# A change to a kernel

A Trainium2 kernel in raw Bass. Each change is traced through the code before it is run; then its result is given, and at the end why.

## The inputs

From the reference program:

~~~python
kernel_name = 'mk_decoder_preln_d1_seqx_r4_d31f13'
~~~

The reference program's inputs, by name, type and shape:

~~~text
x: float32 [4, 512, 256]
ctx_1024: float32 [4, 1024, 256]
L0_attn_Wq: float32 [256, 1024]
L0_attn_bq: float32 [1024]
L0_attn_Wkv: float32 [256, 256]
L0_attn_bkv: float32 [256]
L0_attn_Wo: float32 [1024, 256]
L0_xattn_norm_w: float32 [256]
L0_xattn_norm_b: float32 [256]
L0_xattn_norm1_w: float32 [256]
L0_xattn_norm1_b: float32 [256]
L0_xattn_Wq: float32 [256, 256]
L0_xattn_bq: float32 [256]
L0_xattn_Wk: float32 [256, 256]
L0_xattn_bk: float32 [256]
L0_xattn_Wv: float32 [256, 256]
L0_xattn_bv: float32 [256]
L0_xattn_Wo: float32 [256, 256]
L0_xattn_bo: float32 [256]
L0_ffn_w_router: float32 [256, 64]
L0_ffn_b_router: float32 [64]
L0_ffn_we_gate: float32 [64, 256, 128]
L0_ffn_we_up: float32 [64, 256, 128]
L0_ffn_we_down: float32 [64, 128, 256]
L0_ffn_ws_gate: float32 [256, 128]
L0_ffn_ws_up: float32 [256, 128]
L0_ffn_ws_down: float32 [128, 256]
~~~

## The kernel

This version passes the check below. Parts that the changes do not touch are left out, as marked.

~~~python
import concourse.bass as bass
from concourse import mybir
from contextlib import ExitStack
F32 = mybir.dt.float32
F32R = mybir.dt.float32r
BF16 = mybir.dt.bfloat16
I32 = mybir.dt.int32
U32 = mybir.dt.uint32
ALU = mybir.AluOpType
ACT = mybir.ActivationFunctionType
AX = mybir.AxisListType
P = 128
B, T, D = 4, 512, 256
NT, DC = T // P, D // P
H, HD = 8, 128
S, XH, XE = 1024, 16, 16
SC = S // P
HG, NG = 4, 4
W = P // HG
E, F, K = 64, 128, 8
GR = 8
EPS = 1e-5
SELF_SCALE = float(HD) ** -0.5
CROSS_SCALE = float(XE) ** -0.5
ROUTED = 2.5
NEG = -1e30
REGION = B * T + P
TILES = B * T * K // P + E
P_AT = [P * i * (i + 1) // 2 for i in range(NT)]
PT_AT = [0, 512, 896, 1152]
TRI = P * NT * (NT + 1) // 2
BANK = 512
NORMS = 5
BLOCKS = 4
RING = 4
SLOTS = 4
AHEAD = 7
FIELDS = 4
ROWS_IN = E * REGION + P
ROWS_OUT = TILES * P
FFN_LOADS = 5
CROSS_LOADS = 8 + 2 * DC + 3 * HG
FIRST_MAX_UNIT = 4
HALF = K // 2
N_CONST = 8
class Signal:
    def __init__(self, sem, per_batch, step=1):
        self.sem, self.per_batch, self.step = sem, per_batch, step
    def value(self, b, k):
        return b * (self.per_batch * self.step) + k * self.step
def build(nc, a, out):
    ctx = ExitStack()
    with ctx:
        def sb(name, shape, dt=F32):
            return ctx.enter_context(nc.sbuf_tensor(name, shape, dt))
        def sem(name):
            return ctx.enter_context(nc.semaphore(name))
        def signal(name, per_batch, step=1):
            return Signal(sem(name), per_batch, step)
        X = sb("residual", [P, B * NT, D])
# ... lines 61 to 78 left out
        C = sb("context", [P, SC, D])
# ... lines 80 to 96 left out
        VX = sb("cross_v", [P, SC, XH, XE + 1])
# ... lines 98 to 103 left out
        KS = [sb(f"k_stack{i}", [P, HG, S], F32R) for i in range(2)]
        QS = [sb(f"q_stack{i}", [P, HG, T], F32R) for i in range(2)]
        MP = sb("max_halves", [P, 2, NT, HG])
        MX = sb("max_columns", [P, NT, HG, W])
        PX = [sb(f"cross_probs{i}", [P, 2, T]) for i in range(2)]
        q_whole = sb("q_whole", [P, T])
        QR = [sb(f"q_rows{i}", [P, XE, W]) for i in range(2)]
        OR = sb("out_rows", [P, XE, W])
        RG = sb("cross_row_inv", [P, XE])
        xn = sb("normed", [P, NT, D])
        xnT = sb("normed_t", [P, DC, T])
        QT = [sb(f"q_t{i}", [P, T]) for i in range(2)]
        KT = sb("k_t", [P, T])
        V = sb("v", [P, NT, HD])
        PR = [sb(f"probs{i}", [P, TRI]) for i in range(2)]
        PT = sb("probs_t", [P, TRI])
        wide = sb("wide", [P, H * T])
        OT = wide[:].rearrange("p (h t) -> p h t", h=H)
        CT = wide[:, 0:DC * S].rearrange("p (c s) -> p c s", c=DC)
        O = wide[:, DC * S:DC * S + NT * D].rearrange("p (i d) -> p i d", i=NT)
# ... lines 124 to 135 left out
        region1 = sb("region1", [P, E])
# ... lines 137 to 139 left out
        def in_probs(which, n, inner):
            return PR[which][:, n * NT * E:(n + 1) * NT * E].rearrange(inner, i=NT, g=GR)
        SCR = in_probs(0, 0, "p (i g e) -> p i (g e)")
        SWB = in_probs(0, 1, "p (i g e) -> p i (g e)")
        SRT = in_probs(0, 2, "p (i g e) -> p i g e")
        CMP = in_probs(0, 3, "p (i g e) -> p i g e")
        CMQ = in_probs(0, 4, "p (i g e) -> p i g e")
        SEL = in_probs(1, 0, "p (i g e) -> p i (g e)")
        GS = sb("group_scores", [P, NT, GR])
        TOP = sb("top_scores", [P, NT, K])
        SEL16 = sb("selected16", [P, NT, E], BF16)
        WSUM = sb("weight_sum", [P, NT])
        CNT = sb("expert_counts", [P, E])
        def beside(col, n):
            return PR[1][:, NT * E + col:NT * E + col + n]
        BASE = beside(7 * E, E)
        V8 = sb("slots_sorted", [P, NT, K])
        IDXB = sb("batch_slots", [P, NT, K], U32)
        SLOT1 = sb("token_slots_1", [P, B * NT, K])
        IDX = sb("token_results", [P, B * NT, K], U32)
        WTS = sb("token_weights", [P, B * NT, K])
        ZERO = beside(8 * E, D)
        TF = beside(2 * E, E)
        TI = beside(3 * E, E).bitcast(I32)
        CUM = beside(4 * E, E)
        NEED = beside(5 * E, E).bitcast(I32)
        DD = BASE
        COUNT_I = beside(6 * E, E).bitcast(I32)
        IND = beside(0, 2 * E).rearrange("p (h e) -> p h e", h=2)
        TE = sb("tile_expert", [P, 2])
        TX = sb("tile_excess", [P, 2])
        TBF = sb("tile_fields_f", [P, 2, FIELDS])
        TB = sb("tile_fields", [P, 2, FIELDS], I32)
        TROW = PT[0:1, 0:2 * P * FIELDS].bitcast(I32)
        w_ring = wide[:, 0:RING * 3 * D].rearrange("p (s n) -> p s n", s=RING)
        SG = [wide[:, 3072 + i * F:3072 + (i + 1) * F] for i in range(2)]
        HH = [wide[:, 3328 + i * F:3328 + (i + 1) * F] for i in range(2)]
        HT = [wide[:, 3584 + i * P:3584 + (i + 1) * P] for i in range(2)]
        XS = [PX[0][:].rearrange("p a t -> p (a t)")[:, i * D:(i + 1) * D] for i in range(SLOTS)]
        XT = [PX[1][:].rearrange("p a t -> p (a t)")[:, i * D:(i + 1) * D] for i in range(SLOTS)]
        OS = [QR[i // 2][:].rearrange("p m w -> p (m w)")[:, (i % 2) * D:(i % 2 + 1) * D] for i in range(SLOTS)]
        G = [C[:, j, :] for j in range(K)]
        EQ = QR[0][:].rearrange("p m w -> p (m w)").rearrange("p (j e) -> p j e", e=E)
        s_gate = q_whole[:]
        s_hid = OR[:].rearrange("p m w -> p (m w)")
        rows_in = nc.dram_tensor("rows_in", (ROWS_IN, D), F32, kind="Internal").ap()
        rows_out = nc.dram_tensor("rows_out", (ROWS_OUT, D), F32, kind="Internal").ap()
        table = nc.dram_tensor("tile_rows", (2 * P, FIELDS), I32, kind="Internal").ap()
        PS = ctx.enter_context(nc.psum_tensor("psum", [P, 8 * BANK], F32))
        def bank(n, lo=0, hi=BANK):
            return PS[:, n * BANK + lo:n * BANK + hi]
        S_PS = [bank(3, 384, 512), bank(4, 0, 256), bank(3, 0, 384), bank(2)]
        T_PS = [bank(5), bank(6, 0, 384), bank(1, 0, 256), bank(6, 384, 512)]
# ... lines 193 to 253 left out
        s_zero = sem("zero_rows_ready")
# ... lines 255 to 262 left out
        s_ix = signal("slots_ready", 1)
        s_scat = signal("rows_scattered", NT * K, 16)
        e_ld = [sem(f"tile_loaded{i}") for i in range(SLOTS)]
        e_st = [sem(f"tile_stored{i}") for i in range(SLOTS)]
        e_T = sem("tile_transposed")
        e_XT = sem("tile_t_ready")
        e_GU = sem("gate_up_ready")
        e_SG = sem("silu_ready")
        e_H = sem("hidden_ready")
        e_HP = sem("hidden_transposed")
        e_HT = sem("hidden_t_ready")
        e_D = sem("down_ready")
        e_O = sem("tile_out_ready")
        w_dma = [sem(f"weights_landing{i}") for i in range(2)]
        w_ready = sem("weights_ready")
        s_tab = sem("table_made")
        s_tabc = sem("table_step")
        s_idx = sem("result_row_step")
        s_tabd = sem("table_stored")
        s_tabl = sem("table_loaded")
        s_tabn = sem("table_zero_tile")
# ... lines 284 to 288 left out
        def _(sp):
# ... lines 290 to 293 left out
            sp.dma_start(peT[:], a["position_t"]).then_inc(ld_small, 16)
            sp.dma_start(bq[:], a["L0_attn_bq"].rearrange("(h p) -> p h", p=P), allow_slow_non_contiguous=True).then_inc(ld_small, 16)
            sp.dma_start(bkv[:], a["L0_attn_bkv"].rearrange("(h p) -> p h", p=P), allow_slow_non_contiguous=True).then_inc(ld_small, 16)
            sp.dma_start(wo[:], a["L0_attn_Wo"].rearrange("(h p) n -> p h n", p=P)).then_inc(ld_wo, 16)
            for i in range(1, B):
                sp.dma_start(X[:, i * NT:(i + 1) * NT, :], xv[i]).then_inc(ld_x[i], 16)
            def stack(b, g):
                sp.wait_ge(s_lo.sem, s_lo.value(b, 3 * g + 3))
                for j in range(HG):
                    done = s_stack[g % 2][j].sem
                    for t, (kp, qp) in enumerate(((k_hi, q_hi), (k_lo, q_hi), (k_hi, q_lo), (k_lo, q_lo))):
                        rows, head = slice(W * t, W * t + W), slice(W * j, W * j + W)
                        sp.dma_start(KS[g % 2][rows, j, :].bitcast(F32), kp[head, :].bitcast(F32)).then_inc(done, 16)
                        sp.dma_start(QS[g % 2][rows, j, :].bitcast(F32), qp[head, :].bitcast(F32)).then_inc(done, 16)
            def stack_max(b, g):
                sp.wait_ge(s_mh.sem, s_mh.value(b, g + 1))
                for j in range(HG):
                    sp.dma_start(QS[g % 2][XE:XE + 1, j, :].bitcast(F32),
                                 m_hi[W * j + XE:W * j + XE + 1, :].bitcast(F32)).then_inc(s_aug.sem, 16)
                sp.wait_ge(s_ml.sem, s_ml.value(b, g + 1))
                for j in range(HG):
                    sp.dma_start(QS[g % 2][2 * W + XE:2 * W + XE + 1, j, :].bitcast(F32),
                                 m_lo[W * j + XE:W * j + XE + 1, :].bitcast(F32)).then_inc(s_aug.sem, 16)
# ... lines 317 to 329 left out
            for j in range(HG):
                for b_g, v in ((bq_g, a["L0_xattn_bq"]), (bk_g, a["L0_xattn_bk"])):
                    sp.dma_start(b_g[W * j:W * j + XE, :], v.rearrange("(g j e) -> j e g", j=HG, e=XE)[j],
                                 allow_slow_non_contiguous=True).then_inc(ld_cross, 16)
                sp.dma_start(bk_g[W * j + XE:W * j + XE + 1, :], ones4[j:j + 1, :]).then_inc(ld_cross, 16)
            sp.dma_start(wr[:], a["L0_ffn_w_router"].rearrange("(c p) n -> p c n", p=P)).then_inc(ld_ffn, 16)
# ... lines 336 to 339 left out
            with sp.Fori(0, B) as b:
                stack(b, 0)
                for g in range(NG):
                    stack_max(b, g)
                    if g + 1 < NG:
                        stack(b, g + 1)
            sp.wait_ge(s_tab, 1)
            sp.dma_start(table.rearrange("(h p) f -> p h f", h=2), TB[:]).then_inc(s_tabd, 16)
            sp.wait_ge(s_tabd, 16)
            sp.dma_start(TROW, table.rearrange("(o t) f -> o (t f)", o=1)).then_inc(s_tabl, 16)
            sp.wait_ge(s_tabl, 16)
            sp.dma_start(rows_in[E * REGION:ROWS_IN, :], ZERO).then_inc(s_zero, 16)
            sp.wait_ge(s_zero, 16)
            sp.wait_ge(s_scat.sem, s_scat.value(B, 1))
            def field(t, f, top):
                return sp.value_load(TROW[0:1, bass.ds(t * FIELDS + f, 1)], min_val=0, max_val=top)
            def load_tile(t, slot, freed):
                row = field(t, 0, E * REGION)
                expert = field(t, 3, E)
                if freed is not None:
                    sp.wait_ge(e_T, freed)
                sp.wait_ge(w_ready, expert)
                sp.dma_start(XS[slot], rows_in[bass.ds(row, P), :]).then_inc(e_ld[slot], 16)
            def store_tile(t, slot):
                sp.wait_ge(e_O, t + 3)
                sp.dma_start(rows_out[bass.ds(t * P, P), :], OS[slot]).then_inc(e_st[slot], 16)
            for t in range(AHEAD):
                load_tile(t, t % SLOTS, t - SLOTS + 1 if t >= SLOTS else None)
            with sp.Fori(0, TILES // SLOTS) as n:
                for u in range(SLOTS):
                    load_tile(n * SLOTS + u + AHEAD, (u + AHEAD) % SLOTS, n * SLOTS + u + AHEAD - SLOTS + 1)
                    store_tile(n * SLOTS + u, u)
            ov = out.rearrange("b (i p) d -> (b i) p d", p=P)
            with sp.Fori(0, B * NT) as t:
                sp.wait_ge(s_fin, t + 1)
# ... lines 375 to 377 left out
        def _(pool):
# ... lines 379 to 387 left out
            nc.gpsimd.memset(MX[:], 0.0).then_inc(s_vones, 1)
            pool.wait_ge(s_const0, 2)
            nc.gpsimd.affine_select(out=ident[:], in_=ident[:], compare_op=ALU.not_equal, fill=1.0,
                                    base=0, pattern=[[-1, P]], channel_multiplier=1).then_inc(s_const, 1)
# ... lines 392 to 395 left out
            nc.gpsimd.memset(before16[:], 1.0).then_inc(s_const0, 1)
            nc.gpsimd.iota(region_i, pattern=[[REGION, E]], base=1, channel_multiplier=0).then_inc(s_const0, 1)
            nc.gpsimd.iota(tile_i[:], pattern=[[P, 2]], base=0, channel_multiplier=1).then_inc(s_const0, 1)
            pool.wait_ge(s_const, 3)
            nc.gpsimd.tensor_copy(ident16[:], ident[:]).then_inc(s_const, 1)
            pool.wait_ge(s_const0, 6)
            nc.gpsimd.affine_select(out=lower8[:], in_=lower8[:], compare_op=ALU.is_gt, fill=0.0,
                                    base=0, pattern=[[1, GR], [-1, GR]], channel_multiplier=0).then_inc(s_const, 1)
            nc.gpsimd.affine_select(out=before16[:], in_=before16[:], compare_op=ALU.is_gt, fill=0.0,
                                    base=0, pattern=[[1, P]], channel_multiplier=-1).then_inc(s_const, 1)
            nc.gpsimd.tensor_copy(region1[:], region_i).then_inc(s_const, 1)
            nc.gpsimd.tensor_copy(tile_no[:], tile_i[:]).then_inc(s_const0, 1)
            nc.gpsimd.memset(CNT[:], 0.0).then_inc(s_const0, 1)
            pool.dma_start(table[0:P, 0:2], tile_i[:]).then_inc(s_scat.sem, 16)
            with pool.Fori(0, B) as b:
                pool.wait_ge(s_var.sem, s_var.value(b, 1))
                nc.gpsimd.tensor_tensor(rstd[:, 0:NT], vep[:, 0:NT], mhalf[:, 0:NT], ALU.pow).then_inc(s_rstd.sem, 1)
                pool.wait_ge(s_cvar.sem, s_cvar.value(b, 1))
                nc.gpsimd.tensor_tensor(c_rstd[:], c_vep[:], mhalf[:], ALU.pow).then_inc(s_crstd.sem, 1)
                pool.wait_ge(s_crstd.sem, s_crstd.value(b, 1))
                nc.gpsimd.tensor_tensor(pool_scratch[:], mhalf[:, 0:1], mhalf[:, 0:1], ALU.mult)
                for i in range(SC):
# ... lines 418 to 420 left out
                for n in range(1, NORMS):
                    pool.wait_ge(s_var.sem, s_var.value(b, n + 1))
                    nc.gpsimd.tensor_tensor(rstd[:, 0:NT], vep[:, 0:NT], mhalf[:, 0:NT], ALU.pow).then_inc(s_rstd.sem, 1)
                pool.wait_ge(s_ix.sem, s_ix.value(b, 1))
                nc.gpsimd.tensor_tensor(pool_scratch2[:], mhalf[:, 0:1], mhalf[:, 0:1], ALU.mult)
                for i in range(NT):
                    for j in range(K):
                        nc.gpsimd.indirect_dma_start(
                            out=rows_in, out_offset=bass.IndirectOffsetOnAxis(ap=IDXB[:, i, j:j + 1], axis=0),
                            in_=xr[:, i, :], in_offset=None).then_inc(s_scat.sem, 16)
            gate, up, down = a["L0_ffn_we_gate"], a["L0_ffn_we_up"], a["L0_ffn_we_down"]
            pool.wait_ge(s_tab, 1)
            pool.wait_ge(s_scat.sem, s_scat.value(B, 1))
            def load_expert(e, slot, parity):
                w = w_ring[:, slot, 0:4 * F].rearrange("p (c n) -> p c n", c=DC)
                last_row = pool.value_load(COUNT_I[0:1, bass.ds(e, 1)], min_val=0, max_val=B * T)
                pool.dma_start(w[:, :, 0:F], gate[e].rearrange("(c p) n -> p c n", p=P)).then_inc(w_dma[parity], 16)
                pool.dma_start(w[:, :, F:2 * F], up[e].rearrange("(c p) n -> p c n", p=P)).then_inc(w_dma[parity], 16)
                pool.dma_start(w_ring[:, slot, 4 * F:4 * F + D], down[e]).then_inc(w_dma[parity], 16)
                pool.dma_start(rows_in[bass.ds(e * REGION + last_row, P), :], ZERO).then_inc(w_dma[parity], 16)
            def landed(parity, value):
                pool.wait_ge(w_dma[parity], value)
                nc.gpsimd.sem_inc(w_ready, 1)
            for e in range(RING):
                load_expert(e, e, e % 2)
                if e:
                    landed((e - 1) % 2, 64 * ((e - 1) // 2 + 1))
            with pool.Fori(1, E // RING) as n:
                for u in range(RING):
                    need = pool.value_load(NEED[0:1, bass.ds(n * RING + u - RING, 1)], min_val=1, max_val=TILES + 1)
                    pool.wait_ge(e_D, need)
                    load_expert(n * RING + u, u, u % 2)
                    landed((u + 1) % 2, n * (64 * RING // 2) + 64 * ((u + 1) // 2))
            landed((E - 1) % 2, 64 * E // 2)
            for i in range(SLOTS):
                pool.wait_ge(e_st[i], 16 * (TILES // SLOTS + 1))
            nc.gpsimd.sem_inc(g_use, K)
            pool.wait_ge(s_idx, 4 * B * NT)
            with pool.Fori(0, B) as n:
                pool.wait_ge(g_use, n * (NT * K) + K)
                nc.gpsimd.tensor_copy(IDXB[:].rearrange("p i j -> p (i j)"),
                                      IDX[:, bass.ds(n * NT, NT), :].rearrange("p i j -> p (i j)")).then_inc(s_tabn, 1)
                pool.wait_ge(s_tabn, n + 1)
                for i in range(NT):
                    for j in range(K):
                        if j % HALF == 0:
                            at = 2 * i + j // HALF
                            pool.wait_ge(g_use, n * (NT * K) + i * K + j + HALF)
                            nc.gpsimd.tensor_tensor(carry[:, at:at + 1], mhalf[:, 0:1], mhalf[:, 0:1], ALU.mult)
                        nc.gpsimd.indirect_dma_start(
                            out=G[j], out_offset=None, in_=rows_out,
                            in_offset=bass.IndirectOffsetOnAxis(ap=IDXB[:, i, j:j + 1], axis=0)).then_inc(g_ld[j], 16)
        @block.scalar
        def _(act):
            act.wait_ge(ld_small, 48)
            act.wait_ge(ld_cross, CROSS_LOADS * 16)
            context = a["ctx_1024"].rearrange("b (i p) d -> b p i d", p=P)
            with act.Fori(0, B) as b:
                act.wait_ge(s_batch, b + 1)
                act.dma_start(C[:], context[b]).then_inc(ld_ctx.sem, 16)
                act.wait_ge(s_kv.sem, s_kv.value(b, 1))
                nc.scalar.copy(V[:].rearrange("p i d -> p (i d)"), bank(1)).then_inc(s_kva.sem, 1)
                def probs_t(h):
                    act.wait_ge(s_t.sem, s_t.value(b, h + 1))
                    if h:
                        act.wait_ge(s_pv.sem, s_pv.value(b, h))
                    for j in (1, 2, 3):
                        n = T - P * j
                        last = nc.scalar.copy(PT[:, PT_AT[j]:PT_AT[j] + n], T_PS[j])
                    last.then_inc(s_pta.sem, 1)
                def attn_t(h):
                    act.wait_ge(s_pv.sem, s_pv.value(b, h + 1))
                    nc.scalar.activation(OT[:, h, :], bank(7), ACT.Identity, bias=bkv[:, 1:2]).then_inc(s_oe.sem, 1)
# ... lines 494 to 514 left out
                def high_parts(g):
# ... lines 516 to 519 left out
                    for half in range(2):
                        act.wait_ge(s_pk[half].sem, s_pk[half].value(b, g + 1))
                        nc.scalar.activation(k_hi[:, half * T:(half + 1) * T], bank(half), ACT.Identity,
                                             bias=bk_g[:, g:g + 1]).then_inc(s_hi.sem, 1)
                    act.wait_ge(s_pq.sem, s_pq.value(b, g + 1))
                    nc.scalar.activation(q_hi[:], bank(7), ACT.Identity, bias=bq_g[:, g:g + 1]).then_inc(s_hi.sem, 1)
                    if g:
                        act.wait_ge(s_qr.sem, s_qr.value(b, g))
                    nc.scalar.activation(q_whole[:], bank(7), ACT.Identity, bias=bq_g[:, g:g + 1]).then_inc(s_qw.sem, 1)
                def max_high(g):
                    act.wait_ge(s_mT.sem, s_mT.value(b, g + 1))
                    if g:
                        act.wait_ge(s_aug.sem, s_aug.value(b, g))
                    nc.scalar.mul(m_hi[:], bank(2), -1.0).then_inc(s_mh.sem, 1)
                act.wait_ge(s_scat.sem, s_scat.value(b, 1))
                high_parts(0)
                for g in range(NG):
# ... lines 537 to 539 left out
                    for u in range(SC * 2):
                        n = g * SC * 2 + u
                        act.wait_ge(s_st.sem, s_st.value(b, n + 1))
                        if n >= 2:
                            act.wait_ge(s_pvx.sem, s_pvx.value(b, n - 1))
                        pair = PS[:, (2 + 2 * (u % 2)) * BANK:(4 + 2 * (u % 2)) * BANK]
                        nc.scalar.activation(PX[u % 2][:].rearrange("p j l -> p (j l)"), pair, ACT.Exp,
                                             scale=CROSS_SCALE).then_inc(s_ex.sem, 1)
                act.wait_ge(s_lg.sem, s_lg.value(b, 1))
                nc.scalar.activation(SCR.rearrange("p i e -> p (i e)"), bank(0, 0, NT * E), ACT.Exp,
                                     scale=-1.0).then_inc(s_ez.sem, 1)
                act.wait_ge(s_gu.sem, s_gu.value(b, 1))
                nc.scalar.activation(s_gate, bank(2), ACT.Silu).then_inc(s_sg.sem, 1)
            for i in range(SLOTS):
                nc.scalar.sem_inc(e_st[i], 16)
            nc.scalar.sem_inc(e_O, 2)
            with act.Fori(0, TILES // SLOTS) as n:
                for u in range(SLOTS):
                    t = n * SLOTS + u
                    act.wait_ge(e_GU, t + 1)
                    nc.scalar.activation(SG[u % 2], bank(2 + u % 2, 0, F), ACT.Silu).then_inc(e_SG, 1)
                    act.wait_ge(e_HP, t + 1)
                    nc.scalar.copy(HT[u % 2], bank(4 + u % 2, 0, P)).then_inc(e_HT, 1)
                    act.wait_ge(e_D, t + 2)
                    act.wait_ge(e_st[u], n * 16 + 16)
                    nc.scalar.copy(OS[u], bank(6 + u % 2, 0, D)).then_inc(e_O, 1)
        @block.vector
        def _(dve):
            dve.wait_ge(s_const, N_CONST)
            dve.wait_ge(ld_small, 48)
# ... lines 570 to 576 left out
            with dve.Fori(0, B) as b:
                n_links = [0]
                def link(ins):
                    n_links[0] += 1
                    ins.then_inc(s_dve.sem, 1)
                def linked():
                    dve.wait_ge(s_dve.sem, s_dve.value(b, n_links[0]))
                def settle():
                    linked()
                    link(nc.vector.memset(scratch[:], 0.0))
# ... lines 587 to 601 left out
                def x_row(i):
                    return X[:, b * NT + i, :]
                def xn_row(i):
                    return xn[:, i, :]
# ... lines 606 to 618 left out
                def q_t(h):
                    dve.wait_ge(s_q.sem, s_q.value(b, h + 1))
                    if h >= 2:
                        dve.wait_ge(s_s.sem, s_s.value(b, h - 1))
                    nc.vector.scalar_tensor_tensor(QT[h % 2][:], bank(0), bq[:, h:h + 1], peT[:],
                                                   ALU.add, ALU.add).then_inc(s_qe.sem, 1)
                def probs_t(h):
                    dve.wait_ge(s_t.sem, s_t.value(b, h + 1))
                    if h:
                        dve.wait_ge(s_pv.sem, s_pv.value(b, h))
                    nc.vector.tensor_copy(PT[:, 0:T], T_PS[0]).then_inc(s_ptd.sem, 1)
# ... lines 630 to 657 left out
                def affine(first, w, bias):
                    for c in range(DC):
                        last = nc.vector.tensor_scalar(xnT[:, c, :], bank(first + c), w[:, c:c + 1], bias[:, c:c + 1],
                                                       ALU.mult, ALU.add)
                    last.then_inc(s_xnTe.sem, 1)
# ... lines 663 to 671 left out
                def low_parts(g):
                    for half in range(2):
                        dve.wait_ge(s_hi.sem, s_hi.value(b, 3 * g + half + 1))
                        cols = slice(half * T, (half + 1) * T)
                        nc.vector.scalar_tensor_tensor(k_lo[:, cols], bank(half), bk_g[:, g:g + 1],
                                                       k_hi[:, cols].bitcast(F32), ALU.add, ALU.subtract).then_inc(s_lo.sem, 1)
                    dve.wait_ge(s_qw.sem, s_qw.value(b, g + 1))
                    nc.vector.tensor_tensor(q_lo[:], q_whole[:], q_hi[:].bitcast(F32), ALU.subtract).then_inc(s_lo.sem, 1)
                    if g >= 2:
                        dve.wait_ge(s_o.sem, s_o.value(b, g - 1))
                    nc.vector.transpose(QR[g % 2][:], q_whole[:].rearrange("p (q m) -> p m q", m=XE)).then_inc(s_qr.sem, 1)
                def maxima(g, n):
                    j, i, half = n // (2 * NT), n // 2 % NT, n % 2
                    k = g * 2 * NT * HG + n
                    dve.wait_ge(s_p1.sem, s_p1.value(b, k + 1))
                    nc.vector.tensor_reduce(MP[:, half, i, j:j + 1], bank(k % 2), AX.X, ALU.max).then_inc(s_p1d.sem, 1)
                def max_columns(g):
                    dve.wait_ge(s_p1d.sem, s_p1d.value(b, (g + 1) * 2 * NT * HG))
                    if g:
                        dve.wait_ge(s_mT.sem, s_mT.value(b, g))
                    nc.vector.tensor_tensor(MX[:, :, :, XE], MP[:, 0], MP[:, 1], ALU.max).then_inc(s_mx.sem, 1)
                def max_low(g):
                    dve.wait_ge(s_mh.sem, s_mh.value(b, g + 1))
                    nc.vector.scalar_tensor_tensor(m_lo[:], bank(2), -1.0, m_hi[:].bitcast(F32),
                                                   ALU.mult, ALU.subtract).then_inc(s_ml.sem, 1)
                def out_rows(g):
                    dve.wait_ge(s_pvx.sem, s_pvx.value(b, (g + 1) * SC * 2))
                    nc.vector.transpose(OR[:], bank(6).rearrange("p (q m) -> p m q", m=XE)).then_inc(s_or.sem, 1)
                    dve.wait_ge(s_or.sem, s_or.value(b, g + 1))
                    link(nc.vector.reciprocal(RG[:], OR[:, :, XE]))
                    linked()
                    mine = O[:, g, :].rearrange("p (m e) -> p m e", e=XE)
                    link(nc.vector.tensor_tensor(mine, OR[:, :, 0:XE],
                                                 RG[:].unsqueeze(2).to_broadcast([P, XE, XE]), ALU.mult))
                    linked()
                    nc.vector.tensor_tensor(mine, mine, QR[g % 2][:, :, 0:XE], ALU.add).then_inc(s_o.sem, 1)
# ... lines 708 to 740 left out
                def each(ap):
                    return ap.rearrange("p i e -> p (i e)")
                def over_tiles(row):
                    return row.unsqueeze(1).to_broadcast([P, NT, E])
# ... lines 745 to 802 left out
                for i in range(NT):
                    link(nc.vector.max(V8[:, i, :], SWB[:, i, :]))
                linked()
                link(nc.vector.tensor_copy(SLOT1[:, bass.ds(b * NT, NT), :], V8[:]))
                nc.vector.tensor_scalar(IDXB[:], V8[:], -1.0, None, ALU.add).then_inc(s_ix.sem, 1)
                for i in range(NT):
                    linked()
# ... lines 810 to 815 left out
                dve.wait_ge(s_sg.sem, s_sg.value(b, 1))
                nc.vector.tensor_tensor(s_hid, s_gate, bank(3), ALU.mult).then_inc(s_sh.sem, 1)
                dve.wait_ge(s_sd.sem, s_sd.value(b, 1))
                for i in range(NT):
# ... lines 820 to 824 left out
            steps = [0]
            def then(ins):
                ins.then_inc(s_tabc, 1)
                steps[0] += 1
                dve.wait_ge(s_tabc, steps[0])
            then(nc.vector.tensor_scalar(TI, CNT[:], float(P - 1), None, ALU.add))
            then(nc.vector.tensor_scalar(TI, TI, 7, None, ALU.logical_shift_right))
            then(nc.vector.tensor_copy(TF, TI))
            then(nc.vector.memset(ZERO, 0.0))
            then(nc.vector.memset(IND[:, 0, :], 1.0))
            then(nc.vector.tensor_tensor_scan(CUM, IND[:, 0, :], TF, 0.0, ALU.mult, ALU.add))
            then(nc.vector.tensor_scalar(NEED, CUM, 1.0, None, ALU.add))
            then(nc.vector.tensor_copy(COUNT_I, CNT[:]))
# ... lines 838 to 850 left out
            then(nc.vector.tensor_copy(TB[:], TBF[:]))
            then(nc.vector.tensor_scalar(TB[:, :, 2], TB[:, :, 2], RING - 1, None, ALU.bitwise_and))
            nc.vector.sem_inc(s_tab, 1)
            with dve.Fori(0, B * NT) as t:
                nc.vector.tensor_tensor(EQ, SLOT1[:, t, :].unsqueeze(2).to_broadcast([P, K, E]),
                                        region1[:].unsqueeze(1).to_broadcast([P, K, E]), ALU.is_ge).then_inc(s_idx, 1)
                dve.wait_ge(s_idx, t * 4 + 1)
                nc.vector.tensor_tensor(EQ, EQ, DD.unsqueeze(1).to_broadcast([P, K, E]), ALU.mult).then_inc(s_idx, 1)
                dve.wait_ge(s_idx, t * 4 + 2)
                nc.vector.tensor_reduce(V8[:, 0, :], EQ, AX.X, ALU.add).then_inc(s_idx, 1)
                dve.wait_ge(s_idx, t * 4 + 3)
                nc.vector.scalar_tensor_tensor(IDX[:, t, :], SLOT1[:, t, :], -1.0, V8[:, 0, :], ALU.add, ALU.add).then_inc(s_idx, 1)
                dve.wait_ge(s_idx, t * 4 + 4)
            def tile_t(t, u):
                dve.wait_ge(e_T, t + 1)
                nc.vector.tensor_copy(XT[u % SLOTS], bank(u % 2, 0, D)).then_inc(e_XT, 1)
            nc.vector.sem_inc(e_H, 1)
            for t in range(3):
                tile_t(t, t)
            with dve.Fori(0, TILES // SLOTS) as n:
                for u in range(SLOTS):
                    t = n * SLOTS + u
                    dve.wait_ge(e_SG, t + 1)
                    nc.vector.tensor_tensor(HH[u % 2], SG[u % 2], bank(2 + u % 2, F, 2 * F), ALU.mult).then_inc(e_H, 1)
                    tile_t(t + 3, u + 3)
            with dve.Fori(0, B * NT) as t:
                for j in range(K):
                    dve.wait_ge(g_ld[j], t * 16 + 16)
                    dve.wait_ge(g_use, t * K + K + j)
                    last = nc.vector.scalar_tensor_tensor(X[:, t, :], G[j], WTS[:, t, j:j + 1], X[:, t, :],
                                                          ALU.mult, ALU.add).then_inc(g_use, 1)
                dve.wait_ge(g_use, t * K + 2 * K)
                nc.vector.sem_inc(s_fin, 1)
# ... lines 884 to 891 left out
                def transpose_rows(src, tiles, first_bank):
                    for c in range(DC):
                        for i in range(tiles):
                            at = (first_bank + c * (tiles // NT)) * BANK + i * P
                            last = nc.tensor.transpose(PS[:, at:at + P], src[:, i, c * P:(c + 1) * P], ident[:])
                    return last
# ... lines 898 to 907 left out
                def q_proj(h):
                    if h:
                        pe.wait_ge(s_qe.sem, s_qe.value(b, h))
                    for c in range(DC):
                        last = nc.tensor.matmul(bank(0), wq[:, c, h * HD:(h + 1) * HD], xnT[:, c, :],
                                                start=(c == 0), stop=(c == DC - 1))
                    last.then_inc(s_q.sem, 1)
                def scores(h):
                    pe.wait_ge(s_qe.sem, s_qe.value(b, h + 1))
                    if h == 0:
                        pe.wait_ge(s_kvd.sem, s_kvd.value(b, 1))
                    else:
                        pe.wait_ge(s_exp.sem, s_exp.value(b, h))
                    for i in range(NT):
                        nc.tensor.matmul(S_PS[i], QT[h % 2][:, i * P:(i + 1) * P], KT[:, 0:P * (i + 1)],
                                         start=True, stop=False)
                        last = nc.tensor.matmul(S_PS[i][:, P * i:P * (i + 1)], ident16[:], causal16[:],
                                                start=False, stop=True)
                    last.then_inc(s_s.sem, 1)
                def transposes(h):
                    pe.wait_ge(s_norm.sem, s_norm.value(b, h + 1))
                    if h:
                        pe.wait_ge(s_ptd.sem, s_ptd.value(b, h))
                        pe.wait_ge(s_pta.sem, s_pta.value(b, h))
                    else:
                        pe.wait_ge(s_kva.sem, s_kva.value(b, 1))
                    for j in range(NT):
                        for i in range(j, NT):
                            last = nc.tensor.transpose(T_PS[j][:, P * (i - j):P * (i - j + 1)],
                                                       PR[h % 2][:, P_AT[i] + P * j:P_AT[i] + P * (j + 1)], ident[:])
                    last.then_inc(s_t.sem, 1)
                def attn(h):
                    pe.wait_ge(s_ptd.sem, s_ptd.value(b, h + 1))
                    pe.wait_ge(s_pta.sem, s_pta.value(b, h + 1))
                    if h:
                        pe.wait_ge(s_oe.sem, s_oe.value(b, h))
                    for j in range(NT):
                        last = nc.tensor.matmul(bank(7, P * j), V[:, j, :], PT[:, PT_AT[j]:PT_AT[j] + T - P * j],
                                                start=(j == 0), stop=(j == NT - 1))
                    last.then_inc(s_pv.sem, 1)
# ... lines 948 to 976 left out
                def project(g):
                    for half in range(2):
                        for c in range(DC):
                            last = nc.tensor.matmul(bank(half), wk_g[:, c, g, :], CT[:, c, half * T:(half + 1) * T],
                                                    start=(c == 0), stop=(c == DC - 1))
                        last.then_inc(s_pk[half].sem, 1)
                    for c in range(DC):
                        last = nc.tensor.matmul(bank(7), wq_g[:, c, g, :], xnT[:, c, :],
                                                start=(c == 0), stop=(c == DC - 1))
                    last.then_inc(s_pq.sem, 1)
                def max_scores(g, n):
                    j, i, half = n // (2 * NT), n // 2 % NT, n % 2
                    k = g * 2 * NT * HG + n
                    if n % (2 * NT) == 0:
                        st = s_stack[g % 2][j]
                        pe.wait_ge(st.sem, st.value(b, g // 2 + 1))
                    if n < 2:
                        pe.wait_ge(s_lo.sem, s_lo.value(b, 3 * min(g + 1, NG) if g else 3))
                    if k >= 2:
                        pe.wait_ge(s_p1d.sem, s_p1d.value(b, k - 1))
                    nc.tensor.matmul(bank(k % 2), QS[g % 2][:, j, i * P:(i + 1) * P],
                                     KS[g % 2][:, j, half * T:(half + 1) * T], start=True, stop=True).then_inc(s_p1.sem, 1)
                def gap(g):
                    pe.wait_ge(s_mx.sem, s_mx.value(b, g + 1))
                    if g:
                        pe.wait_ge(s_ex.sem, s_ex.value(b, g * 2 * SC))
                    for i in range(NT):
                        last = nc.tensor.transpose(bank(2, i * P, i * P + P), MX[:, i].rearrange("p j w -> p (j w)"), ident[:])
                    last.then_inc(s_mT.sem, 1)
                    if g + 1 < NG:
                        if g:
                            pe.wait_ge(s_lo.sem, s_lo.value(b, 3 * g + 3))
                        pe.wait_ge(s_qr.sem, s_qr.value(b, g + 1))
                        project(g + 1)
                def cross_scores(g, u):
                    c, n = u // 2, g * 2 * SC + u
                    if u < 2:
                        pe.wait_ge(s_ml.sem, s_ml.value(b, g + 1))
                        pe.wait_ge(s_aug.sem, s_aug.value(b, g + 1))
                    else:
                        pe.wait_ge(s_ex.sem, s_ex.value(b, n - 1))
                    for jj in range(2):
                        j = 2 * (u % 2) + jj
                        last = nc.tensor.matmul(bank(2 + 2 * (u % 2) + jj), KS[g % 2][:, j, c * P:(c + 1) * P],
                                                QS[g % 2][:, j, :], start=True, stop=True)
                    last.then_inc(s_st.sem, 1)
                def cross_pv(g, u):
                    c, n = u // 2, g * 2 * SC + u
                    pe.wait_ge(s_ex.sem, s_ex.value(b, n + 1))
                    if u < 2 and g:
                        pe.wait_ge(s_or.sem, s_or.value(b, g))
                    for jj in range(2):
                        j = 2 * (u % 2) + jj
                        last = nc.tensor.matmul(PS[W * j:W * j + XE + 1, 6 * BANK:7 * BANK], VX[:, c, HG * g + j, :],
                                                PX[u % 2][:, jj, :], start=(c == 0), stop=(c == SC - 1))
                    last.then_inc(s_pvx.sem, 1)
# ... lines 1033 to 1089 left out
            def transposes_of(slot, bank_no, loaded, freed):
                pe.wait_ge(e_ld[slot], loaded)
                if freed is not None:
                    pe.wait_ge(e_XT, freed)
                for c in range(DC):
                    last = nc.tensor.transpose(bank(bank_no, c * P, (c + 1) * P), XS[slot][:, c * P:(c + 1) * P], ident[:])
                last.then_inc(e_T, 1)
            def ring_slot(t):
                return pe.value_load(TROW[0:1, bass.ds(t * FIELDS + 2, 1)], min_val=0, max_val=RING - 1)
            def gate_up(t, u, freed):
                slot = ring_slot(t)
                pe.wait_ge(e_XT, t + 1)
                if freed is not None:
                    pe.wait_ge(e_H, freed)
                for c in range(DC):
                    last = nc.tensor.matmul(bank(2 + u % 2, 0, 2 * F), XT[u % SLOTS][:, c * P:(c + 1) * P],
                                            w_ring[:, bass.ds(slot, 1), c * 2 * F:(c + 1) * 2 * F].squeeze(1),
                                            start=(c == 0), stop=(c == DC - 1))
                last.then_inc(e_GU, 1)
# ... lines 1109 to 1123 left out
NAMES = ['x', 'ctx_1024', 'L0_attn_Wq', 'L0_attn_bq', 'L0_attn_Wkv', 'L0_attn_bkv', 'L0_attn_Wo',
# ... lines 1125 to 1128 left out
def kernel(**inputs):
# ... lines 1130 to 1140 left out
    aps = {n: nc.dram_tensor("in_" + n, v.shape, F32, kind="ExternalInput").ap() for n, v in arrays.items()}
    out = nc.dram_tensor("out", (B, T, D), F32, kind="ExternalOutput").ap()
# ... lines 1143 to 1146 left out
~~~

## The check

Each version is built for the chip and then run in the instruction-level simulator with its race detector on. The run must end, and the outputs must be finite and agree with the reference within bounds. A version can fail by a data race, a semaphore race, a deadlock, NaN or inf, wrong values, a read of memory that it has not written, or a refusal by the build. The simulator fills memory that was never written with NaN and refuses most reads of bytes that still belong to an earlier tile.

## Change 1, to the kernel above

~~~diff
--- before.py
+++ after.py
@@ -41,6 +41,8 @@
 FFN_LOADS = 5
 CROSS_LOADS = 8 + 2 * DC + 3 * HG
 FIRST_MAX_UNIT = 4
+PARTS = TILES // (4 * B * 4)
+PK = -(-K // PARTS)
 HALF = K // 2
 N_CONST = 8
 class Signal:
@@ -155,10 +157,11 @@
         BASE = beside(7 * E, E)
         V8 = sb("slots_sorted", [P, NT, K])
         IDXB = sb("batch_slots", [P, NT, K], U32)
-        SLOT1 = sb("token_slots_1", [P, B * NT, K])
-        IDX = sb("token_results", [P, B * NT, K], U32)
+        SLOT1 = sb("token_slots_1", [P, B * NT, PARTS * PK])
+        IDX = sb("token_results", [P, B * NT, PARTS * PK], U32)
         WTS = sb("token_weights", [P, B * NT, K])
         ZERO = beside(8 * E, D)
+        MOVE = beside(8 * E + D, PK * E).rearrange("p (j e) -> p j e", e=E)
         TF = beside(2 * E, E)
         TI = beside(3 * E, E).bitcast(I32)
         CUM = beside(4 * E, E)
@@ -178,6 +181,7 @@
         XS = [PX[0][:].rearrange("p a t -> p (a t)")[:, i * D:(i + 1) * D] for i in range(SLOTS)]
         XT = [PX[1][:].rearrange("p a t -> p (a t)")[:, i * D:(i + 1) * D] for i in range(SLOTS)]
         OS = [QR[i // 2][:].rearrange("p m w -> p (m w)")[:, (i % 2) * D:(i % 2 + 1) * D] for i in range(SLOTS)]
+        OS2 = [QR[i][:].rearrange("p m w -> p (m w)").rearrange("p (i d) -> p i d", d=D) for i in range(2)]
         G = [C[:, j, :] for j in range(K)]
         EQ = QR[0][:].rearrange("p m w -> p (m w)").rearrange("p (j e) -> p j e", e=E)
         s_gate = q_whole[:]
@@ -263,7 +267,7 @@
         s_ix = signal("slots_ready", 1)
         s_scat = signal("rows_scattered", NT * K, 16)
         e_ld = [sem(f"tile_loaded{i}") for i in range(SLOTS)]
-        e_st = [sem(f"tile_stored{i}") for i in range(SLOTS)]
+        e_st = [sem(f"tiles_stored{i}") for i in range(2)]
         e_T = sem("tile_transposed")
         e_XT = sem("tile_t_ready")
         e_GU = sem("gate_up_ready")
@@ -349,26 +353,29 @@
             sp.dma_start(TROW, table.rearrange("(o t) f -> o (t f)", o=1)).then_inc(s_tabl, 16)
             sp.wait_ge(s_tabl, 16)
             sp.dma_start(rows_in[E * REGION:ROWS_IN, :], ZERO).then_inc(s_zero, 16)
-            sp.wait_ge(s_zero, 16)
             sp.wait_ge(s_scat.sem, s_scat.value(B, 1))
-            def field(t, f, top):
-                return sp.value_load(TROW[0:1, bass.ds(t * FIELDS + f, 1)], min_val=0, max_val=top)
-            def load_tile(t, slot, freed):
-                row = field(t, 0, E * REGION)
-                expert = field(t, 3, E)
-                if freed is not None:
-                    sp.wait_ge(e_T, freed)
-                sp.wait_ge(w_ready, expert)
-                sp.dma_start(XS[slot], rows_in[bass.ds(row, P), :]).then_inc(e_ld[slot], 16)
-            def store_tile(t, slot):
-                sp.wait_ge(e_O, t + 3)
-                sp.dma_start(rows_out[bass.ds(t * P, P), :], OS[slot]).then_inc(e_st[slot], 16)
-            for t in range(AHEAD):
-                load_tile(t, t % SLOTS, t - SLOTS + 1 if t >= SLOTS else None)
-            with sp.Fori(0, TILES // SLOTS) as n:
-                for u in range(SLOTS):
-                    load_tile(n * SLOTS + u + AHEAD, (u + AHEAD) % SLOTS, n * SLOTS + u + AHEAD - SLOTS + 1)
-                    store_tile(n * SLOTS + u, u)
+            gate, up, down = a["L0_ffn_we_gate"], a["L0_ffn_we_up"], a["L0_ffn_we_down"]
+            def load_expert(e, slot, parity):
+                w = w_ring[:, slot, 0:4 * F].rearrange("p (c n) -> p c n", c=DC)
+                last_row = sp.value_load(COUNT_I[0:1, bass.ds(e, 1)], min_val=0, max_val=B * T)
+                sp.dma_start(w[:, :, 0:F], gate[e].rearrange("(c p) n -> p c n", p=P)).then_inc(w_dma[parity], 16)
+                sp.dma_start(w[:, :, F:2 * F], up[e].rearrange("(c p) n -> p c n", p=P)).then_inc(w_dma[parity], 16)
+                sp.dma_start(w_ring[:, slot, 4 * F:4 * F + D], down[e]).then_inc(w_dma[parity], 16)
+                sp.dma_start(rows_in[bass.ds(e * REGION + last_row, P), :], ZERO).then_inc(w_dma[parity], 16)
+            def landed(parity, value):
+                sp.wait_ge(w_dma[parity], value)
+                nc.sync.sem_inc(w_ready, 1)
+            for e in range(RING):
+                if e:
+                    landed((e - 1) % 2, 64 * ((e - 1) // 2 + 1))
+                load_expert(e, e, e % 2)
+            with sp.Fori(1, E // RING) as n:
+                for u in range(RING):
+                    need = sp.value_load(NEED[0:1, bass.ds(n * RING + u - RING, 1)], min_val=1, max_val=TILES + 1)
+                    landed((u + 1) % 2, n * (64 * RING // 2) + 64 * ((u + 1) // 2))
+                    sp.wait_ge(e_D, need)
+                    load_expert(n * RING + u, u, u % 2)
+            landed((E - 1) % 2, 64 * E // 2)
             ov = out.rearrange("b (i p) d -> (b i) p d", p=P)
             with sp.Fori(0, B * NT) as t:
                 sp.wait_ge(s_fin, t + 1)
@@ -428,38 +435,33 @@
                         nc.gpsimd.indirect_dma_start(
                             out=rows_in, out_offset=bass.IndirectOffsetOnAxis(ap=IDXB[:, i, j:j + 1], axis=0),
                             in_=xr[:, i, :], in_offset=None).then_inc(s_scat.sem, 16)
-            gate, up, down = a["L0_ffn_we_gate"], a["L0_ffn_we_up"], a["L0_ffn_we_down"]
-            pool.wait_ge(s_tab, 1)
-            pool.wait_ge(s_scat.sem, s_scat.value(B, 1))
-            def load_expert(e, slot, parity):
-                w = w_ring[:, slot, 0:4 * F].rearrange("p (c n) -> p c n", c=DC)
-                last_row = pool.value_load(COUNT_I[0:1, bass.ds(e, 1)], min_val=0, max_val=B * T)
-                pool.dma_start(w[:, :, 0:F], gate[e].rearrange("(c p) n -> p c n", p=P)).then_inc(w_dma[parity], 16)
-                pool.dma_start(w[:, :, F:2 * F], up[e].rearrange("(c p) n -> p c n", p=P)).then_inc(w_dma[parity], 16)
-                pool.dma_start(w_ring[:, slot, 4 * F:4 * F + D], down[e]).then_inc(w_dma[parity], 16)
-                pool.dma_start(rows_in[bass.ds(e * REGION + last_row, P), :], ZERO).then_inc(w_dma[parity], 16)
-            def landed(parity, value):
-                pool.wait_ge(w_dma[parity], value)
-                nc.gpsimd.sem_inc(w_ready, 1)
-            for e in range(RING):
-                load_expert(e, e, e % 2)
-                if e:
-                    landed((e - 1) % 2, 64 * ((e - 1) // 2 + 1))
-            with pool.Fori(1, E // RING) as n:
-                for u in range(RING):
-                    need = pool.value_load(NEED[0:1, bass.ds(n * RING + u - RING, 1)], min_val=1, max_val=TILES + 1)
-                    pool.wait_ge(e_D, need)
-                    load_expert(n * RING + u, u, u % 2)
-                    landed((u + 1) % 2, n * (64 * RING // 2) + 64 * ((u + 1) // 2))
-            landed((E - 1) % 2, 64 * E // 2)
-            for i in range(SLOTS):
-                pool.wait_ge(e_st[i], 16 * (TILES // SLOTS + 1))
+            pool.wait_ge(s_tabl, 16)
+            pool.wait_ge(s_zero, 16)
+            def load_tile(t, slot, freed):
+                row = pool.value_load(TROW[0:1, bass.ds(t * FIELDS, 1)], min_val=0, max_val=E * REGION)
+                expert = pool.value_load(TROW[0:1, bass.ds(t * FIELDS + 3, 1)], min_val=0, max_val=E)
+                if freed is not None:
+                    pool.wait_ge(e_T, freed)
+                pool.wait_ge(w_ready, expert)
+                pool.dma_start(XS[slot], rows_in[bass.ds(row, P), :]).then_inc(e_ld[slot], 16)
+            def store_tiles(t, pair):
+                pool.wait_ge(e_O, t + 1 + 3)
+                pool.dma_start(rows_out[bass.ds(t * P, 2 * P), :].rearrange("(i p) d -> p i d", p=P),
+                               OS2[pair]).then_inc(e_st[pair], 16)
+            for t in range(AHEAD):
+                load_tile(t, t % SLOTS, t - SLOTS + 1 if t >= SLOTS else None)
+            with pool.Fori(0, TILES // SLOTS) as n:
+                for u in range(SLOTS):
+                    load_tile(n * SLOTS + u + AHEAD, (u + AHEAD) % SLOTS, n * SLOTS + u + AHEAD - SLOTS + 1)
+                    if u % 2:
+                        store_tiles(n * SLOTS + u - 1, u // 2)
+            for i in range(2):
+                pool.wait_ge(e_st[i], 16 * (TILES // SLOTS))
             nc.gpsimd.sem_inc(g_use, K)
-            pool.wait_ge(s_idx, 4 * B * NT)
+            pool.wait_ge(s_idx, 4 * B * NT * PARTS)
             with pool.Fori(0, B) as n:
                 pool.wait_ge(g_use, n * (NT * K) + K)
-                nc.gpsimd.tensor_copy(IDXB[:].rearrange("p i j -> p (i j)"),
-                                      IDX[:, bass.ds(n * NT, NT), :].rearrange("p i j -> p (i j)")).then_inc(s_tabn, 1)
+                nc.gpsimd.tensor_copy(IDXB[:], IDX[:, bass.ds(n * NT, NT), 0:K]).then_inc(s_tabn, 1)
                 pool.wait_ge(s_tabn, n + 1)
                 for i in range(NT):
                     for j in range(K):
@@ -550,10 +552,8 @@
                                      scale=-1.0).then_inc(s_ez.sem, 1)
                 act.wait_ge(s_gu.sem, s_gu.value(b, 1))
                 nc.scalar.activation(s_gate, bank(2), ACT.Silu).then_inc(s_sg.sem, 1)
-            for i in range(SLOTS):
-                nc.scalar.sem_inc(e_st[i], 16)
             nc.scalar.sem_inc(e_O, 2)
-            with act.Fori(0, TILES // SLOTS) as n:
+            def act_tiles(n, first):
                 for u in range(SLOTS):
                     t = n * SLOTS + u
                     act.wait_ge(e_GU, t + 1)
@@ -561,8 +561,12 @@
                     act.wait_ge(e_HP, t + 1)
                     nc.scalar.copy(HT[u % 2], bank(4 + u % 2, 0, P)).then_inc(e_HT, 1)
                     act.wait_ge(e_D, t + 2)
-                    act.wait_ge(e_st[u], n * 16 + 16)
+                    if u % 2 == 0 and not first:
+                        act.wait_ge(e_st[u // 2], n * 16)
                     nc.scalar.copy(OS[u], bank(6 + u % 2, 0, D)).then_inc(e_O, 1)
+            act_tiles(0, True)
+            with act.Fori(1, TILES // SLOTS) as n:
+                act_tiles(n, False)
         @block.vector
         def _(dve):
             dve.wait_ge(s_const, N_CONST)
@@ -803,7 +807,7 @@
                 for i in range(NT):
                     link(nc.vector.max(V8[:, i, :], SWB[:, i, :]))
                 linked()
-                link(nc.vector.tensor_copy(SLOT1[:, bass.ds(b * NT, NT), :], V8[:]))
+                link(nc.vector.tensor_copy(SLOT1[:, bass.ds(b * NT, NT), 0:K], V8[:]))
                 nc.vector.tensor_scalar(IDXB[:], V8[:], -1.0, None, ALU.add).then_inc(s_ix.sem, 1)
                 for i in range(NT):
                     linked()
@@ -831,6 +835,7 @@
             then(nc.vector.tensor_scalar(TI, TI, 7, None, ALU.logical_shift_right))
             then(nc.vector.tensor_copy(TF, TI))
             then(nc.vector.memset(ZERO, 0.0))
+            then(nc.vector.memset(SLOT1[:, :, K:PARTS * PK], 1.0))
             then(nc.vector.memset(IND[:, 0, :], 1.0))
             then(nc.vector.tensor_tensor_scan(CUM, IND[:, 0, :], TF, 0.0, ALU.mult, ALU.add))
             then(nc.vector.tensor_scalar(NEED, CUM, 1.0, None, ALU.add))
@@ -851,28 +856,34 @@
             then(nc.vector.tensor_copy(TB[:], TBF[:]))
             then(nc.vector.tensor_scalar(TB[:, :, 2], TB[:, :, 2], RING - 1, None, ALU.bitwise_and))
             nc.vector.sem_inc(s_tab, 1)
-            with dve.Fori(0, B * NT) as t:
-                nc.vector.tensor_tensor(EQ, SLOT1[:, t, :].unsqueeze(2).to_broadcast([P, K, E]),
-                                        region1[:].unsqueeze(1).to_broadcast([P, K, E]), ALU.is_ge).then_inc(s_idx, 1)
-                dve.wait_ge(s_idx, t * 4 + 1)
-                nc.vector.tensor_tensor(EQ, EQ, DD.unsqueeze(1).to_broadcast([P, K, E]), ALU.mult).then_inc(s_idx, 1)
-                dve.wait_ge(s_idx, t * 4 + 2)
-                nc.vector.tensor_reduce(V8[:, 0, :], EQ, AX.X, ALU.add).then_inc(s_idx, 1)
-                dve.wait_ge(s_idx, t * 4 + 3)
-                nc.vector.scalar_tensor_tensor(IDX[:, t, :], SLOT1[:, t, :], -1.0, V8[:, 0, :], ALU.add, ALU.add).then_inc(s_idx, 1)
-                dve.wait_ge(s_idx, t * 4 + 4)
             def tile_t(t, u):
                 dve.wait_ge(e_T, t + 1)
                 nc.vector.tensor_copy(XT[u % SLOTS], bank(u % 2, 0, D)).then_inc(e_XT, 1)
             nc.vector.sem_inc(e_H, 1)
             for t in range(3):
                 tile_t(t, t)
-            with dve.Fori(0, TILES // SLOTS) as n:
-                for u in range(SLOTS):
-                    t = n * SLOTS + u
-                    dve.wait_ge(e_SG, t + 1)
-                    nc.vector.tensor_tensor(HH[u % 2], SG[u % 2], bank(2 + u % 2, F, 2 * F), ALU.mult).then_inc(e_H, 1)
-                    tile_t(t + 3, u + 3)
+            def dve_tile(t, u):
+                dve.wait_ge(e_SG, t + 1)
+                nc.vector.tensor_tensor(HH[u % 2], SG[u % 2], bank(2 + u % 2, F, 2 * F), ALU.mult).then_inc(e_H, 1)
+                tile_t(t + 3, u + 3)
+            for part in range(PARTS):
+                cols = slice(part * PK, part * PK + PK)
+                with dve.Fori(0, B * NT) as m:
+                    t, step = m * SLOTS + part * B * NT * SLOTS, m * 4 + part * B * NT * 4
+                    dve_tile(t, 0)
+                    nc.vector.tensor_tensor(MOVE, SLOT1[:, m, cols].unsqueeze(2).to_broadcast([P, PK, E]),
+                                            region1[:].unsqueeze(1).to_broadcast([P, PK, E]), ALU.is_ge).then_inc(s_idx, 1)
+                    dve_tile(t + 1, 1)
+                    dve.wait_ge(s_idx, step + 1)
+                    nc.vector.tensor_tensor(MOVE, MOVE, DD.unsqueeze(1).to_broadcast([P, PK, E]), ALU.mult).then_inc(s_idx, 1)
+                    dve_tile(t + 2, 2)
+                    dve.wait_ge(s_idx, step + 2)
+                    nc.vector.tensor_reduce(V8[:, 0, 0:PK], MOVE, AX.X, ALU.add).then_inc(s_idx, 1)
+                    dve_tile(t + 3, 3)
+                    dve.wait_ge(s_idx, step + 3)
+                    nc.vector.scalar_tensor_tensor(IDX[:, m, cols], SLOT1[:, m, cols], -1.0, V8[:, 0, 0:PK],
+                                                   ALU.add, ALU.add).then_inc(s_idx, 1)
+                    dve.wait_ge(s_idx, step + 4)
             with dve.Fori(0, B * NT) as t:
                 for j in range(K):
                     dve.wait_ge(g_ld[j], t * 16 + 16)
~~~

### Trace

1. Hunks in order.
 - Constants PARTS and PK are added.
 - SLOT1 and IDX widen from K to PARTS*PK columns. MOVE is a new view in PR[1], and OS2 is a pair view of QR.
 - e_st shrinks from four semaphores to two.
 - SP loses tile loads and stores and gains the expert loads (w_dma, w_ready, COUNT_I, NEED, w_ring).
 - Pool loses expert loads and gains load_tile and store_tiles (TROW, XS, OS2, rows_in, rows_out). Its index copy takes 0:K.
 - ACT drops the seeding of e_st and waits on e_st only for even u, not on the first trip.
 - DVE memsets SLOT1's tail. The index loop (s_idx) moves between dve_tile calls and uses MOVE instead of EQ.

2. Numbers. TILES = 4*512*8/128 + 64 = 192. PARTS = 192 // 64 = 3, PK = 3, and PARTS*PK = 9. B*NT = 16, and 3*16 = 48 = TILES // SLOTS, so every tile trip is covered. Columns are 0:3, 3:6 and 6:9. Growth is 16*4 bytes in each of two tensors, 128 bytes per partition, too small for a space sum.

3. Where does MOVE lie? `beside(8 * E + D, PK * E)` begins at 256+512+256 = 1024 and ends at 1216. PR[1] has TRI = 1280 columns. ZERO holds 768..1024, BASE/DD 704..768, COUNT_I 640..704 and NEED 576..640. None overlaps MOVE, so SP's reads of ZERO, COUNT_I and NEED during the tile phase do not meet DVE's writes.

4. Is column 8 of SLOT1 written before it is read? Batches write `SLOT1[:, bass.ds(b * NT, NT), 0:K]`, and `memset(SLOT1[:, :, K:PARTS * PK], 1.0)` writes column 8 under a `then` wait. `then` counts its own steps, so the added instruction shifts its waits consistently. IDX column 8 is computed from finite data, and Pool copies only `0:K`.

5. DVE index chain. For part p and row m, step = 4m + 64p. The second op waits for step+1, the reduce for step+2, the final op for step+3, and the trip ends at step+4. First trip: 1, 2, 3, 4. Part 1, m=0: 65 to 68. Last (part 2, m=15): step 188, ending at 192. Each read of MOVE or V8 follows a semaphore wait, not mere queue order. The Trainium skill's Vector engine page warns that back-to-back Vector ops do not make a same-engine read-after-write safe; these waits supply it. The next trip's MOVE write follows the reduce, and the next V8 write follows the step+4 wait. Pool's `4 * B * NT * PARTS` is 192, as it should be.

6. Tile order on DVE. t = 4m + 64p, then t+1, t+2, t+3 with u = 0..3: the same order and e_H/e_XT increments as before. Last tile is 60+128+3 = 191, with tile_t(194). The inserted ops wait only on DVE's own increments, so they add no cycle. EQ in QR[0] is no longer used in the tile phase, so OS does not collide with it there.

7. Expert loads on SP. SP waits s_tab, s_tabl, then all scatters, before any pad write to rows_in. w_ring lies in wide, whose earlier uses end before s_tab as they did for Pool. For e=1, `landed(0, 64)` comes before load 1. At n=1: u=0 waits parity 1 at 128 (experts 1 and 3); u=1 waits parity 0 at 192 (0, 2, 4). Last trip n=15: u=0 waits 1920, u=3 waits parity 0 at 1920+128 = 2048; the closing wait is parity 1 at 2048. Only one expert's four DMAs are in flight at a time, and each wait asks for the full sum, so no partial increments can satisfy it. All these copies are F32 to F32, so the DMA page's rule that casting belongs to GpSimd is not touched.

8. Does Pool read anything too early? TROW is guarded by `pool.wait_ge(s_tabl, 16)` and the zero tile by `s_zero`. The removed s_scat wait on Pool is replaced through SP: scatters complete, then experts load, then w_ready rises, and load_tile waits `w_ready, expert`. A real tile's expert field must be at least 1 for that; the lines that fill it are left out, but the old loader relied on the same w_ready wait for pad rows. XS (PX[0]) is free once s_tab has been reached and all scatters are complete; the same w_ready wait covers both.

9. Pair stores. OS[0] and OS[1] are the halves of QR[0], OS[2] and OS[3] of QR[1]; OS2[i] is [P, 2, 256] over the same 512 columns. The DRAM side "(i p) d -> p i d" puts tile t in i=0 and t+1 in i=1. e_O begins with 2, so tile t+1 copied means t+4, which is `t + 1 + 3`. Last pair: t=190, rows 24320..24576, exactly ROWS_OUT. Table index reaches 198*4+3 = 795, inside 1024.

10. OS reuse. For n=1, u=0, ACT waits e_st[0] ≥ 16, the store of tiles 0 and 1. Tile 5 rides on the wait for tile 4, because both overwrite OS2[0]. u=2 waits e_st[1] ≥ 16. At n=47 the wait is 752. Pool's final wait is 768 = 48*16 on both. At most one store per semaphore is in flight, since the next needs e_O from a copy behind the wait. The gather from rows_out follows those waits.

11. Can the later store close a cycle? Let L be the last tile of expert x-4 and y the first tile of x. Load y can wait for down of L. ACT must first copy OS for L-1. If L-1 is even, that waits for stores (L-5, L-4), issued after load L+3. A cycle needs y ≤ L+3, where y = L+1+s and s counts the tiles of three middle experts. It therefore needs s ≤ 2, an empty expert among them. The mean is 16384/64 = 256 rows per expert, two or more tiles, so s is about 6. SP's landed(e-1) now precedes the wait on e_D, so finished weights are announced without waiting. An empty expert in the drawn data cannot be excluded from the printed lines, but looks unlikely.

12. Tail. Load 198 waits e_T ≥ 195; tile_t(194) also expects e_T 195, so PE supplies it. Pool then reaches g_use, while SP reaches s_fin independently.

13. Weighing. No printed line gives a certain fault. The riskiest new access is Pool's tile load from rows_in while SP zeroes pad rows and fills weights; `pool.wait_ge(w_ready, expert)` with `sp.wait_ge(w_dma[parity], value)` closes it. The remaining doubt is slot back-pressure with an empty expert and the omitted PE loop. The forecast is a pass.

Verdict before the run: it passes the check (chance of passing: 85 in 100).

### Result

The version passed the check.

## Why change 1 passed

A near version deadlocked:

~~~text
DeadlockException: Deadlock detected!
simulate(): machine quiescent with 11 timeline(s) still parked — deadlock:
  Core 0: SP waits for PE, PE waits for DVE, DVE waits for ACT, ACT waits for PL, PL waits for SP.
  The program has branches, so an instruction said to be still to come may never run.
  Core 0: SP is stuck at I-5556 (FusedRegOps, just before kernel.py:360): down_ready (Sem196) is 70 and must be >= 71. PE I-5326 (Matmult, kernel.py:1132) adds 1 on each pass of its loop, and PE is stuck in that loop at I-5338; 3 more instructions would add to it.
[cut]
~~~

From that version to this one:

~~~diff
--- before.py
+++ after.py
@@ -367,13 +367,13 @@
                 nc.sync.sem_inc(w_ready, 1)
             for e in range(RING):
-                load_expert(e, e, e % 2)
                 if e:
                     landed((e - 1) % 2, 64 * ((e - 1) // 2 + 1))
+                load_expert(e, e, e % 2)
             with sp.Fori(1, E // RING) as n:
                 for u in range(RING):
                     need = sp.value_load(NEED[0:1, bass.ds(n * RING + u - RING, 1)], min_val=1, max_val=TILES + 1)
+                    landed((u + 1) % 2, n * (64 * RING // 2) + 64 * ((u + 1) // 2))
                     sp.wait_ge(e_D, need)
                     load_expert(n * RING + u, u, u % 2)
-                    landed((u + 1) % 2, n * (64 * RING // 2) + 64 * ((u + 1) // 2))
             landed((E - 1) % 2, 64 * E // 2)
             ov = out.rearrange("b (i p) d -> (b i) p d", p=P)
~~~

The place most exposed is SP's load of expert x. It waits for the down product of L, the last tile of expert x-4, while Pool must load tiles ahead before it stores. This version runs `landed(...)` for expert x-1 before `sp.wait_ge(e_D, need)`, so only tiles of expert x or later depend on that wait.

The near version announced x-1 after that wait. Its message has `down_ready` at 70 and needing 71. `NEED` is `CUM + 1`, so L is tile 69, and tiles 0 to 68 are done over the initial 1 implied by `act.wait_ge(e_D, t + 2)`. ACT must copy tile 68 before it makes `HT` for 69. That copy waits for the store of tiles 64 and 65, which Pool issues after load 72. If load 72 or an earlier one needs expert x-1, the ring SP, PE, DVE, ACT, PL, SP closes; The cut message does not print Pool's wait, but it says that PL waits for SP, and `w_ready` is the only semaphore in Pool's tile loop that SP raises.

That needs at most two tiles in the two experts between. Now three experts lie between, so three nonempty ones put x's first tile at 73 or later for this L. The rule is from the code and the message: the readiness of finished weights must not be announced behind a wait that can itself need that announcement.

On a chip. No chip run of this version is shown, and a pass in the simulator leaves that open.

The trace in hindsight. The forecast was right. Step 11 decided it: it found the load-before-store cycle, the bound "y ≤ L+3", and that `landed` "now precedes the wait on e_D". The bound fits the near run: L = 69 gives load 72. Step 7's counts recompute to 128, 192, 1920 and 2048, and step 10's to 752 and 768. Step 11's "s is about 6" is a guess from the mean, and the near run suggests that two adjacent experts can hold two tiles or fewer together. Its doubt about an empty expert is settled for the checked inputs only; other routings are not run. Steps 8, 11 and 12 lean on left-out lines for the table fields and the PE loop.

To carry over. When expert loads and their readiness signals move to another queue, check that finished weights are announced before any wait on downstream tiles. Then count how many tiles the loader must run ahead before the store that those tiles need.
